# A change to a kernel

A Trainium2 kernel in raw Bass. Each change is traced through the code before it is run; then its result is given, and at the end why.

## The kernel

This version passes the check below. Parts that the changes do not touch are left out, as marked.

~~~python
import concourse.bass as bass
from concourse import mybir
from contextlib import ExitStack
def preact_conv_token_attention(
    nc, x, conv_w, conv_b, bn_g, bn_b, bn_m, bn_v, w_qkvT, b_qkv, w_oT, b_o, ln1_g, ln1_b,
    w1T, b1, w2T, b2, ln2_g, ln2_b, pos, const, out,
):
    f32, bf16, fp16, u32 = mybir.dt.float32, mybir.dt.bfloat16, mybir.dt.float16, mybir.dt.uint32
    ALU, ACT, AX = mybir.AluOpType, mybir.ActivationFunctionType, mybir.AxisListType.X
    B, C, H, _ = x.shape
    HW = H * H
    NB = 128 // C
    G = B // NB
    NH, HD = 8, C // 8
    K, HALF = 192, 96
    KS, DIL = 7, 5
    U = 30
    RQ, BLKS, BW = 30, 6, 5 * H
    XI, RT, RING = 4, 7, 40
    IW = RQ * H
    OUT_T, CUT = 11, (3 * H, 2 * H)
    FCH, FL = 32, 379
    PADDED = FCH * FL
# ... lines 24 to 30 stand in the diff
    imp_flat = [nc.dram_tensor(f"imp_flat{n}", [NB * PADDED, 1], f32).ap() for n in range(2)]
    parts_dram = nc.dram_tensor("parts_dram", [G, 3, NB, 120, H], bf16).ap()
    ctx = ExitStack()
    with ctx:
        def sb(name, shape, dt=f32):
            return ctx.enter_context(nc.sbuf_tensor(name, shape, dt))
        def pb(name, shape, dt=f32):
            return ctx.enter_context(nc.psum_tensor(name, shape, dt))
        counted = {}
        def raised(name, per=1, step=1):
            s = ctx.enter_context(nc.semaphore(name))
            counted[s.name] = per, step
            return s
        def upto(s, g, k=None):
            per, step = counted[s.name]
            return step * (per * g + (per if k is None else k + 1))
        NCONST = const.shape[1]
        cst = sb("cst", [128, NCONST])
        at = [0]
        def take(p, n):
            v = cst[0:p, at[0]:at[0] + n]
            at[0] += n
            return v
# ... lines 54 to 60 stand in the diff
        row_cols = take(H, 2)
        first_chunk = take(128, NB)
# ... lines 63 to 72 stand in the diff
        wv = sb("wv", [128, 128])
        wo = sb("wo", [128, 128])
        w1 = sb("w1", [128, 2, 128])
        w2 = sb("w2", [128, 64])
        qk_bias = sb("qk_bias", [128, 2])
        b1_col = sb("b1_col", [128, 1])
        rep = sb("rep", [HALF, 7, NB, C])
        bn = sb("bn", [H, 8])
        eps_col = sb("eps_col", [128, 2])
        X = sb("X", [128, XI, IW])
        xt = sb("xt", [112, 4, 512])
        rt = sb("rt", [112, RT, 512])
        imp_b = sb("imp_b", [128, 2 * IW], bf16)
        wgt = sb("wgt", [128, 2, 4 * H])
        res = sb("res", [128, RING * H])
        stats = sb("stats", [128, 28, 6])
        mom = sb("mom", [128, G * NB, 6])
        cvr = sb("cvr", [KS * OUT_T, 2, CW])
        y7 = sb("y7", [H, NB, KS, H])
        yy = sb("yy", [H, NB, H])
        ge = sb("ge", [H, NB, H])
# ... lines 94 to 101 stand in the diff
        eq = sb("eq", [H, NB, H], bf16)
        cg = sb("cg", [H, NB, H], bf16)
        ce = sb("ce", [H, NB, H])
        tot = sb("tot", [H, 8])
        off = sb("off", [H, 16])
        startend = sb("startend", [H, 2 * NB])
        cs = sb("cs", [H, NB, 112], bf16)
        hot_a = sb("hot_a", [H, NB, K], bf16)
        hot = sb("hot", [H, NB, K], bf16)
        im = ce
        parts = sb("parts", [H, 3, NB, H], bf16)
        col = sb("col", [HALF, 8])
        pixf = sb("pixf", [HALF, 3, 8])
        idx = sb("idx", [HALF, 2, 3, 8], u32)
        tok_x = sb("tok_x", [HALF, 2, 8, C])
        tok_pos = sb("tok_pos", [HALF, 8, C])
        tok_imp = sb("tok_imp", [HALF, 8])
        diag = sb("diag", [C, 256])
        tok2 = [sb(f"tok{n}", [HALF, 8, C]) for n in range(2)]
        tok_t = sb("tok_t", [128, K])
        q_t = sb("q_t", [128, K])
        k_t = sb("k_t", [128, K])
        vpad = sb("vpad", [HALF, 2, NB * NH + 3, 8])
        qm = sb("qm", [128, NH, K])
        pr = sb("pr", [HALF, 2, NH, K])
# ... lines 127 to 131 left out
        act_t = sb("act_t", [128, K])
        hid = sb("hid", [128, 2, K])
# ... lines 134 to 137 left out
        cv = pb("cv", [128, 512])
        xb = pb("xb", [128, 512])
        tr = pb("tr", [128, 512])
        ib = pb("ib", [128, 512])
        sc = pb("sc", [128, 2, 512])
        pp = pb("pp", [128, 512])
        ms = pb("ms", [128, 512])
        COUNT, OFFS, TOTS, THR = 440, 468, 476, 484
        cst_in = raised("cst_in", 1, 16)
        ready = raised("ready", 1, 16)
        w_in = raised("w_in", 1, 64)
        dve_set = raised("dve_set", 3)
        bn_rstd = raised("bn_rstd")
        x_in = [raised(f"x_in{i}", 1, 64) for i in range(XI)]
        x_pad = raised("x_pad", 1)
        xt_tr = raised("xt_tr", U)
        xt_cp = raised("xt_cp", U)
        tab_w = [raised(f"tab_w{i}", 1, 16) for i in range(4)]
        var_ok = raised("var_ok", NB)
        rstd_ok = raised("rstd_ok", NB)
        xn_ok = raised("xn_ok", 3 * NB)
        conv_ok = raised("conv_ok", 16)
        cv_cp = raised("cv_cp", 16)
        cv_w = [raised(f"cv_w{i}", NB, 16) for i in range(2)]
        y7_in = [raised(f"y7_in{b}", 1, 32) for b in range(NB)]
        y_ok = raised("y_ok", NB)
        gelu_ok = raised("gelu_ok")
        imp_ok = raised("imp_ok", 2)
# ... lines 166 to 171 stand in the diff
        tsel_ok = raised("tsel_ok")
        tb_ok = raised("tb_ok")
        tot_ok = raised("tot_ok")
        off_ok = raised("off_ok")
        hot_ok = raised("hot_ok")
        pick_ok = raised("pick_ok")
        im_ok = raised("im_ok")
        part_ok = raised("part_ok")
        parts_w = raised("parts_w", 1, 16)
        idx_ok = raised("idx_ok")
        tok_in = raised("tok_in", 1, 24 * 16)
        diag_ok = raised("diag_ok")
        rep_ok = raised("rep_ok")
        tok_ok = raised("tok_ok")
        tokt_ok = raised("tokt_ok")
        tokt_cp = raised("tokt_cp")
        qkv_ok = raised("qkv_ok")
        qk_cp = raised("qk_cp", 2)
        v_cp = raised("v_cp")
        qm_ok = raised("qm_ok", 4 * NB)
        s_ok = raised("s_ok", 32)
        least_ok = raised("least_ok", 32)
        e_ok = raised("e_ok", 32)
# ... lines 195 to 202 left out
        wo_ok = raised("wo_ok")
        v1_ok = raised("v1_ok")
        r1_ok = raised("r1_ok")
        t1_ok = raised("t1_ok")
        t1_tr = raised("t1_tr")
        t1_cp = raised("t1_cp")
        h_ok = raised("h_ok")
        h_cp = raised("h_cp")
        ff_ok = raised("ff_ok")
        v2_ok = raised("v2_ok")
        r2_ok = raised("r2_ok")
        t2_ok = raised("t2_ok")
        scat = raised("scat", 1, 8 * 16)
        rt_in = [raised(f"rt_in{i}", 1, 16) for i in range(RT)]
        ib_in = [raised(f"ib_in{i}", 2, 48) for i in range(2)]
        pad_w = raised("pad_w", 1, 64)
        rt_tr = raised("rt_tr", U)
        ib_ok = raised("ib_ok", U)
        wgt_ok = raised("wgt_ok", U)
        res_ok = raised("res_ok", U)
        fin_ok = raised("fin_ok", U)
        out_w = [raised(f"out_w{i}", 1, 64) for i in range(4)]
        own = {e: ctx.enter_context(nc.semaphore(f"own_{e}")) for e in ("dve", "act", "pool")}
# ... lines 226 to 233 stand in the diff
        SLOTS = range(INTO, U * G + BACK + 1)
        TWO_BANKS = next(g for g in range(G + 1) if U * g + BACK > U * (G - 1) + INTO + U - 1)
        def back_bank(g, u):
            return xb if g >= TWO_BANKS and u % 2 else tr
        def at(slot, first, n=1):
            g, k = (slot - first) // U, (slot - first) % U
            return [(g, k)] if k < n and 0 <= g < G else []
        def images(slot, first, n=1):
            return [(g, b, slot - first - U * g - BASE[b]) for g in range(G) for b in range(NB)
                    if 0 <= slot - first - U * g - BASE[b] < n]
        score_at, turn_at, value_at, mask_at = {}, {}, {}, {}
        for v, at0 in enumerate((0, 5, 12, 17)):
            for d, ks in enumerate(((0, 1), (2,), (3, 4), (5,), (6, 7))):
                score_at[at0 + d] = [8 * v + k for k in ks]
            for d, ks in enumerate(((0, 1), (2,), (3,), (4, 5), (6, 7))):
                turn_at[at0 + 3 + d] = [8 * v + k for k in ks]
            for d in range(4):
                value_at[at0 + 6 + d] = (2 * v + d // 2, d % 2)
                if v:
                    mask_at[at0 - 2 + d] = 4 * v + d
        rounds = [[] for _ in range(U)]
        round_end = {}
        for b in range(NB):
# ... lines 257 to 286 left out
        def _(sp):
# ... lines 288 to 314 left out
            sp.dma_start(conv_rows[:, KS * OUT_T * CW:CBLK], zrow[0:2 * NB, 0:CBLK - KS * OUT_T * CW]).then_inc(pad_w, 16)
# ... lines 316 to 329 left out
            def imp_parts_in(g, b):
# ... lines 331 to 335 left out
                elif g:
# ... lines 337 to 347 left out
            def round_out(g, r):
# ... lines 349 to 352 left out
                sp.dma_start(conv_rows[2 * b + q, 0:KS * OUT_T * CW].rearrange("(p x) -> p x", x=CW), cvr[:, q, :]
                             ).then_inc(cv_w[q], 16)
            def taps_in(g, b):
# ... lines 356 to 361 left out
                for q in range(2):
                    taps = conv_rows[2 * b + q].rearrange("(k x) -> k x", k=KS)[:, 0:55 * (H + 15)]
                    sp.dma_start(y7[55 * q:55 * q + 55, b], taps.rearrange("k (p r) -> p k r", r=H + 15)[:, :, 0:H]
# ... lines 365 to 371 left out
            def flat_load(g):
                sp.wait_ge(imp_w, upto(imp_w, g))
                sp.wait_ge(pad_w, upto(pad_w, 0))
                if g:
                    sp.wait_ge(cnt_ok, upto(cnt_ok, g - 1))
                sp.dma_start(flat[:], imp_flat[g % 2].rearrange("(p f) o -> p (f o)", f=FL)).then_inc(flat_in, 16)
# ... lines 378 to 385 left out
            for s in SLOTS:
# ... lines 387 to 413 left out
                for g, n in at(s, IMP_IN):
                    imp_load(g)
                for g, n in at(s, PARTS_OUT):
# ... lines 417 to 421 left out
        def _(pe):
            mm = nc.tensor.matmul
            def unit_in(g, u):
                n = U * g + u
                for b in range(NB):
                    if (RQ * b) // 4 == u:
                        m = NB * g + b
                        pe.wait_ge(x_in[m % XI], upto(x_in[m % XI], m // XI))
                if g == 0 and u >= 2:
                    pe.wait_ge(xt_cp, upto(xt_cp, 0, n - 2))
                elif g:
                    pe.wait_ge(xt_cp, upto(xt_cp, 0, n - 1))
                if u == 0:
                    pe.wait_ge(x_pad, upto(x_pad, 0))
                bank = tr if g == 0 and u % 2 else xb
                for r in range(4):
                    b, k = divmod(4 * u + r, RQ)
                    last = nc.tensor.transpose(bank[0:H, 128 * r:128 * r + 128], X[:, (NB * g + b) % XI, H * k:H * k + H], ident)
                last.then_inc(xt_tr, 1)
            def conv_part(g, r, first, last_z):
                b, q, half = r // 4, r // 2 % 2, r % 2
                m = NB * g + b
                if first == 0:
                    if r:
                        pe.wait_ge(cv_cp, upto(cv_cp, g, r - 1))
                    elif g:
                        pe.wait_ge(cv_cp, upto(cv_cp, g - 1))
                for z in range(first, last_z):
# ... lines 450 to 456 stand in the diff
            searched, backed, backed_xb = [], [], []
            sc_read, pp_read, ms_read = ([], []), [], []
            def count(g, k):
# ... lines 460 to 466 stand in the diff
                bank = back_bank(g, u)
                if bank is tr:
                    for value in backed[-1:]:
                        pe.wait_ge(res_ok, value)
                    for value in searched[-1:]:
                        pe.wait_ge(small_rd, value)
                    backed.append(upto(res_ok, g, u))
                else:
                    pe.wait_ge(xt_cp, upto(xt_cp, G - 1))
                    for value in backed_xb[-1:]:
                        pe.wait_ge(res_ok, value)
                    backed_xb.append(upto(res_ok, g, u))
                pe.wait_ge(rt_in[n % RT], upto(rt_in[n % RT], n // RT))
                for r in range(4):
                    last = nc.tensor.transpose(bank[:, H * r:H * r + H], rt[0:H, n % RT, 128 * r:128 * r + 128], ident[0:H, 0:H])
                last.then_inc(rt_tr, 1)
            def spread(g, u):
                for b in range(NB):
                    if (RQ * b) // 4 == u:
                        pe.wait_ge(ib_in[b % 2], upto(ib_in[b % 2], g, b // 2))
                if u:
                    pe.wait_ge(wgt_ok, upto(wgt_ok, g, u - 1))
                elif g:
                    pe.wait_ge(wgt_ok, upto(wgt_ok, g - 1))
                at0 = 4 * H * u % (2 * IW)
                mm(ib[:, 0:4 * H], bones[:], imp_b[:, at0:at0 + 4 * H], start=True, stop=True).then_inc(ib_ok, 1)
            def thresholds(g):
                for value in backed[-1:]:
                    pe.wait_ge(res_ok, value)
                searched.append(upto(small_rd, g, TOPK_STEPS))
                pe.wait_ge(tsel_ok, upto(tsel_ok, g))
                mm(tr[0:H, THR:THR + NB], ones[:, 0:H], tsel[:], start=True, stop=True).then_inc(tb_ok, 1)
            def offsets(g):
                for value in backed[-1:]:
                    pe.wait_ge(res_ok, value)
                searched.append(upto(small_rd, g))
                pe.wait_ge(tot_ok, upto(tot_ok, g))
                mm(tr[0:H, OFFS:OFFS + 8], tri, tot[:], start=True, stop=True)
                mm(tr[0:H, TOTS:TOTS + 8], ones[0:H, 0:H], tot[:], start=True, stop=True).then_inc(off_ok, 1)
            def pick(g):
# ... lines 507 to 511 left out
                for half in range(2):
                    for b in range(NB):
                        last = mm(sc[0:HALF, half, 112 * b:112 * b + 112], hot[:, b, HALF * half:HALF * half + HALF],
                                  cs[:, b, :], start=True, stop=True)
                last.then_inc(pick_ok, 1)
            def moments_spread(g):
# ... lines 518 to 521 left out
                mm(pp[0:HALF, 0:256], ones[0:C, 0:HALF], diag[:], start=True, stop=True).then_inc(rep_ok, 1)
# ... lines 523 to 529 left out
            def project(g):
# ... lines 531 to 538 left out
                mm(sc[:, 0, 0:K], wq[:], tok_t[:], start=True, stop=True)
                mm(sc[:, 1, 0:K], wk[:], tok_t[:], start=True, stop=True)
                for half in range(2):
                    last = mm(ms[0:HALF, 128 * half:128 * half + 128], tok_t[:, HALF * half:HALF * half + HALF], wv[:],
                              start=True, stop=True)
                last.then_inc(qkv_ok, 1)
            def scores(g, k):
# ... lines 546 to 553 left out
                for h in range(2):
                    last = mm(sc[0:HALF, k % 2, K * h:K * h + K], qm[:, 2 * pair + h, HALF * half:HALF * half + HALF],
# ... lines 556 to 568 left out
            def values(g, unit):
# ... lines 570 to 576 left out
                for hh in range(2):
                    for kh in range(2):
                        for q in range(4):
                            h = 4 * hh + q
                            last = mm(ms[32 * q:32 * q + 32, HALF * hh:HALF * hh + HALF], vpad[:, kh, NH * b + h:NH * b + h + 4, :].rearrange("p h d -> p (h d)"),
# ... lines 582 to 596 left out
            def mix_out(g):
                pe.wait_ge(oa_cp, upto(oa_cp, g))
                ms_read.append((v1_ok, upto(v1_ok, g)))
                for half in range(2):
                    last = mm(ms[0:HALF, 128 * half:128 * half + 128], act_t[:, HALF * half:HALF * half + HALF], wo[:],
# ... lines 602 to 611 left out
            def feed_in(g):
# ... lines 613 to 616 left out
                for pair in range(2):
                    last = mm(sc[:, 1, K * pair:K * pair + K], w1[:, pair, :], act_t[:], start=True, stop=True)
                last.then_inc(h_ok, 1)
            def feed_last(g):
                pe.wait_ge(h_cp, upto(h_cp, g))
                ms_read.append((v2_ok, upto(v2_ok, g)))
                for half in range(2):
                    for pair in range(2):
                        last = mm(ms[0:HALF, 128 * half + 64 * pair:128 * half + 64 * pair + 64],
# ... lines 626 to 628 left out
            for s in SLOTS:
# ... lines 630 to 651 left out
                for g, n in at(s, MASKS):
                    thresholds(g)
                for g, n in at(s, RANKS):
# ... lines 655 to 672 left out
                for g, n in at(s, SEARCH, TOPK_STEPS):
                    count(g, n)
                for g, n in at(s, 0, U):
                    for part in rounds[n][1:2]:
                        conv_part(g, part[0], part[1], part[2])
                for g, n in at(s, SCORES, U):
                    if n in value_at:
                        (values_turn if value_at[n][1] else values)(g, value_at[n][0])
                for g, n in at(s, PICK):
                    pick(g)
                for g, n in at(s, MIX):
                    mix(g)
        @block.scalar
        def _(act):
            mine = [0]
            A = nc.scalar.activation
            def link(ins):
                mine[0] += 1
                ins.then_inc(own["act"], 1)
                act.wait_ge(own["act"], mine[0])
            def unit_in(g, u):
                n = U * g + u
                act.wait_ge(xt_tr, upto(xt_tr, g, u))
                if n >= 4:
                    act.wait_ge(tab_w[n % 4], upto(tab_w[n % 4], n // 4 - 1))
                else:
# ... lines 699 to 704 stand in the diff
                if half == 0 and (g or b):
                    act.wait_ge(cv_w[q], upto(cv_w[q], 0, NB * g + b - 1))
                rows = cvr[:, q, :].rearrange("p (r j) -> p r j", j=H + 15)[:, 3 * half:5 if half else 3, 15:H + 15]
                nc.scalar.copy(rows, cv[0:KS * OUT_T, 0:CUT[half]].rearrange("p (r j) -> p r j", j=H)).then_inc(cv_cp, 1)
            def importance(g):
                act.wait_ge(y_ok, upto(y_ok, g))
                link(A(ge[:].rearrange("p b j -> p (b j)"), yy[:].rearrange("p b j -> p (b j)"), ACT.Gelu,
                       scale=bn[:, 5:6], bias=bn[:, 6:7]))
                A(ge[:], ge[:], ACT.Exp, scale=-1.0).then_inc(gelu_ok, 1)
            def unit_back(g, u):
                n = U * g + u
                act.wait_ge(ib_ok, upto(ib_ok, g, u))
                if n >= 2:
                    act.wait_ge(res_ok, upto(res_ok, 0, n - 2))
                for b, at0, w in spans(u):
                    last = A(wgt[:, n % 2, at0:at0 + w], ib[:, at0:at0 + w], ACT.Identity, scale=mom[:, NB * g + b, 2:3],
                             bias=eps_col[:, 1:2])
                last.then_inc(wgt_ok, 1)
            def embed(g):
                act.wait_ge(tokt_ok, upto(tokt_ok, g))
                nc.scalar.copy(tok_t[:], pp[:, 0:K]).then_inc(tokt_cp, 1)
            def project(g):
                act.wait_ge(qkv_ok, upto(qkv_ok, g))
# ... lines 728 to 730 left out
                A(q_t[:], sc[:, 0, 0:K], ACT.Identity, scale=-HD ** -0.5, bias=qk_bias[:, 0:1]).then_inc(qk_cp, 1)
                A(k_t[:], sc[:, 1, 0:K], ACT.Identity, bias=qk_bias[:, 1:2]).then_inc(qk_cp, 1)
            def exps(g, k):
# ... lines 734 to 737 left out
                elif pair == 0 and g:
                    act.wait_ge(pt_tr, upto(pt_tr, g - 1))
                for h in range(2):
                    last = A(pr[:, unit % 2, 2 * pair + h, :], sc[0:HALF, k % 2, K * h:K * h + K], ACT.Exp,
                             scale=-1.0, bias=least[:, k % 2, h:h + 1])
                last.then_inc(e_ok, 1)
            def turn(g, k):
# ... lines 745 to 748 left out
                elif k % 4 == 0 and g:
# ... lines 750 to 752 left out
            def values(g, unit):
# ... lines 754 to 756 left out
                elif g:
                    act.wait_ge(ot_tr, upto(ot_tr, g - 1))
                nc.scalar.copy(o_t[:], ms[:, 0:2 * HALF].rearrange("p (a q) -> p a q", a=2)).then_inc(ot_cp, 1)
            def mix(g):
                act.wait_ge(oa_tr, upto(oa_tr, g))
                nc.scalar.copy(act_t[:], ms[:, 256:256 + K]).then_inc(oa_cp, 1)
            def feed(g):
                act.wait_ge(t1_tr, upto(t1_tr, g))
                nc.scalar.copy(act_t[:], ms[:, 256:256 + K]).then_inc(t1_cp, 1)
            def feed_in(g):
                act.wait_ge(h_ok, upto(h_ok, g))
                A(hid[:].rearrange("p a q -> p (a q)"), sc[:, 1, 0:2 * K], ACT.Relu, bias=b1_col[:]).then_inc(h_cp, 1)
            for m in range(1, XI):
                for s in range(4):
                    load_x(act, m, s)
            for s in SLOTS:
                if s == 24:
                    act.wait_ge(ready, 16 * NL)
                    link(nc.scalar.mul(qk_bias[:, 0:1], qk_bias[:, 0:1], -HD ** -0.5))
                for g, n in at(s, INTO, U):
                    unit_in(g, n)
                for g, n in at(s, SCORES, U):
                    for k in turn_at.get(n, [])[0:1]:
                        turn(g, k)
                for g, n in at(s, SCORES, U):
                    for k in score_at.get(n, [])[0:1]:
                        exps(g, k)
                for g, n in at(s, BACK - 1, U):
                    unit_back(g, n)
                for g, n in at(s, SCORES, U):
                    for k in turn_at.get(n, [])[1:2]:
                        turn(g, k)
                for g, n in at(s, SCORES, U):
                    for k in score_at.get(n, [])[1:2]:
                        exps(g, k)
# ... lines 792 to 797 stand in the diff
                for g, n in at(s, MIX):
                    mix(g)
                for g, n in at(s, MIX + 3):
                    feed(g)
                for g, n in at(s, MIX + 4):
                    feed_in(g)
                for g, n in at(s, EMBED + 2):
                    embed(g)
                for g, n in at(s, EMBED + 3):
                    project(g)
                for g, n in at(s, GELU):
                    importance(g)
        @block.gpsimd
        def _(pool):
            gp = nc.gpsimd
            mine = [0]
            def link(ins):
                mine[0] += 1
                ins.then_inc(own["pool"], 1)
                pool.wait_ge(own["pool"], mine[0])
            def normalise(g, b, part):
                m = NB * g + b
                if part == 0:
                    pool.wait_ge(var_ok, upto(var_ok, g, b))
# ... lines 822 to 826 left out
                gp.tensor_scalar(v, v, mom[:, m, 3:4], mom[:, m, 2:3], ALU.add, ALU.mult).then_inc(xn_ok, 1)
            def split(g, n):
# ... lines 829 to 832 left out
                if n < 2:
                    link(gp.tensor_copy(parts[:, n], im[:]))
                    link(gp.tensor_tensor(im[:], im[:], parts[:, n], ALU.subtract))
# ... lines 836 to 851 left out
            def masked(g, j):
# ... lines 853 to 857 left out
                for h in range(2 * pair, 2 * pair + 2):
                    last = gp.tensor_scalar(qm[:, h, :], q_t[:], head_mask[:, NH * b + h:NH * b + h + 1], 1.0, ALU.mult, ALU.mult)
                last.then_inc(qm_ok, 1)
            def finish(g, u):
                pool.wait_ge(res_ok, upto(res_ok, g, u))
                first = 4 * H * ((U * g + u) % (RING // 4))
                for b, at0, w in spans(u):
                    v = res[:, first + at0:first + at0 + w]
                    last = gp.tensor_scalar(v, v, 1.0, mom[:, NB * g + b, 0:1], ALU.mult, ALU.add)
# ... lines 867 to 873 left out
            for s in SLOTS:
# ... lines 875 to 891 left out
                for g, n in at(s, GATHER, 12):
# ... lines 893 to 896 left out
                for k in range(3):
                    for g, n in at(s, SPLIT[k]):
# ... lines 899 to 903 left out
        def _(dve):
            v = nc.vector
            mine = [0]
            def post(ins):
                mine[0] += 1
                ins.then_inc(own["dve"], 1)
            def sync():
                dve.wait_ge(own["dve"], mine[0])
            def link(ins):
                post(ins)
                sync()
            CHUNKS = (0, 460, 918, 1376, 1834, 2292, 2750, 3026, 3300)
            def piece(m, n):
                if n == 0:
                    dve.wait_ge(x_in[m % XI], upto(x_in[m % XI], m // XI))
                p = 128 if n < 6 else 64
                lo, hi = CHUNKS[n], CHUNKS[n + 1]
                post(v.bn_stats(stats[0:p, n, :], X[0:p, m % XI, lo:hi]))
            def moments(m):
                sync()
                post(v.tensor_copy(stats[0:C, 8:16, :], stats[C:2 * C, 0:8, :]))
                post(v.tensor_copy(stats[0:C, 16:22, :], stats[2 * C:3 * C, 0:6, :]))
                post(v.tensor_copy(stats[0:C, 22:28, :], stats[3 * C:4 * C, 0:6, :]))
                sync()
                link(v.bn_aggr(mom[0:C, m, 0:2], stats[0:C].rearrange("p a b -> p (a b)")))
                post(v.tensor_scalar(mom[0:C, m, 3:4], mom[0:C, m, 0:1], -1.0, None, ALU.mult))
                post(v.tensor_scalar(mom[0:C, m, 4:5], mom[0:C, m, 1:2], EPS, None, ALU.add))
                sync()
                post(v.tensor_copy(mom[C:2 * C, m, :], mom[0:C, m, :]))
# ... lines 933 to 957 stand in the diff
                dve.wait_ge(small_rd, upto(small_rd, g, TOPK_STEPS))
                dve.wait_ge(imp_in, upto(imp_in, g))
                if g:
                    dve.wait_ge(part_ok, upto(part_ok, g - 1))
                for b in range(NB):
                    post(v.tensor_scalar(gt[:, b], imp[:, b], tb[:, b:b + 1], None, ALU.is_gt))
                    post(v.tensor_scalar(eq[:, b], imp[:, b], tb[:, b:b + 1], None, ALU.is_equal))
                sync()
                for b in range(NB):
                    post(v.tensor_tensor_scan(cg[:, b], gt[:, b], zrow[:], 0.0, ALU.add, ALU.add))
                    post(v.tensor_tensor_scan(ce[:, b], eq[:, b], zrow[:], 0.0, ALU.add, ALU.add))
                sync()
                link(v.tensor_copy(tot[:, 0:NB], cg[:, :, H - 1]))
                v.tensor_copy(tot[:, NB:2 * NB], ce[:, :, H - 1]).then_inc(tot_ok, 1)
            def find_ranks(g):
                dve.wait_ge(off_ok, upto(off_ok, g))
                post(v.tensor_copy(off[:, 0:8], tr[0:H, OFFS:OFFS + 8]))
                v.tensor_scalar(off[:, 8:12], tr[0:H, TOTS:TOTS + 4], -1.0, float(K), ALU.mult, ALU.add).then_inc(small_rd, 1)
                dve.wait_ge(small_rd, upto(small_rd, g))
                for b in range(NB):
                    post(v.tensor_scalar(ce[:, b], ce[:, b], off[:, 4 + b:5 + b], off[:, 8 + b:9 + b], ALU.add, ALU.min))
                post(v.tensor_tensor(off[:, 12:16], off[:, 4:8], off[:, 8:12], ALU.min))
                sync()
                for b in range(NB):
                    post(v.scalar_tensor_tensor(cs[:, b, 0:H], cg[:, b], off[:, b:b + 1], ce[:, b], op0=ALU.add, op1=ALU.add))
                post(v.tensor_tensor(startend[:, 0:NB], off[:, 0:4], off[:, 12:16], ALU.add))
                sync()
                post(v.tensor_copy(startend[:, NB:2 * NB], cs[:, :, H - 1]))
            def find_hot(g):
                sync()
                for b in range(NB):
                    post(v.tensor_scalar(hot_a[:, b], iota_k, startend[:, b:b + 1], None, ALU.is_ge))
                sync()
                for b in range(NB - 1):
                    post(v.scalar_tensor_tensor(hot[:, b], iota_k, startend[:, NB + b:NB + b + 1], hot_a[:, b],
                                                op0=ALU.is_lt, op1=ALU.mult))
                v.scalar_tensor_tensor(hot[:, NB - 1], iota_k, startend[:, 2 * NB - 1:2 * NB], hot_a[:, NB - 1],
                                       op0=ALU.is_lt, op1=ALU.mult).then_inc(hot_ok, 1)
            def find_rest(g):
# ... lines 997 to 999 left out
                v.scalar_tensor_tensor(im[:].rearrange("p b j -> p (b j)"), gt[:].rearrange("p b j -> p (b j)"), 0.5,
                                       imp[:].rearrange("p b j -> p (b j)"), op0=ALU.is_lt, op1=ALU.mult).then_inc(im_ok, 1)
            def find_index(g, half):
                dve.wait_ge(pick_ok, upto(pick_ok, g))
                sync()
                for b in range(NB):
                    k = NB * half + b
                    post(v.tensor_scalar(junk[0:HALF, H * b:H * b + H], sc[0:HALF, half, 112 * b:112 * b + H], slot_col[:, half:half + 1], None,
                                         ALU.is_le, ALU.add, accum_out=col[:, k:k + 1]))
# ... lines 1009 to 1011 left out
                for half in range(2):
# ... lines 1013 to 1015 left out
                    post(v.scalar_tensor_tensor(pixf[:, 2, ks], rows, float(H), col[:, ks], op0=ALU.mult, op1=ALU.add))
                    post(v.scalar_tensor_tensor(pixf[:, 0, ks], col[:, ks], 480.0, offs, op0=ALU.mult, op1=ALU.add))
                sync()
                post(v.tensor_tensor(pixf[:, 0], pixf[:, 0], tab_base, ALU.add))
                post(v.tensor_tensor(pixf[:, 1], pixf[:, 2], imp_base, ALU.add))
# ... lines 1021 to 1027 left out
            def importance(g, n):
# ... lines 1029 to 1031 left out
                link(v.tensor_scalar(yy[:, b], ge[:, b], 1.0, None, ALU.add))
                v.reciprocal(ge[:, b], yy[:, b]).then_inc(imp_ok, 1)
            def diagonals(g):
                eye = ident[0:C, 0:C].unsqueeze(1).to_broadcast([C, NB, C])
                for half, kind in enumerate((0, 2)):
                    last = v.tensor_tensor(diag[:, 128 * half:128 * half + 128].rearrange("p (b c) -> p b c", c=C), eye,
                                           mom[0:C, NB * g:NB * g + NB, kind].unsqueeze(2).to_broadcast([C, NB, C]), ALU.mult)
# ... lines 1039 to 1041 left out
            def embed(g):
# ... lines 1043 to 1051 left out
                for half in range(2):
                    ks = slice(NB * half, NB * half + NB)
                    post(v.tensor_tensor(tok[:, ks], tok[:, ks], r, ALU.mult))
                sync()
                link(v.tensor_tensor(tok[:], tok[:], tok_imp[:].unsqueeze(2).to_broadcast([HALF, 8, C]), ALU.mult))
                v.tensor_tensor(tok[:], tok[:], tok_pos[:], ALU.add).then_inc(tok_ok, 1)
            def value_rows(g):
                dve.wait_ge(qkv_ok, upto(qkv_ok, g))
                for half in range(2):
                    last = v.tensor_tensor(vpad[:, half, 0:NB * NH, 0:HD],
                                           ms[0:HALF, 128 * half:128 * half + 128].rearrange("p (h d) -> p h d", d=HD),
                                           rep[:, 0].rearrange("p b (h d) -> p (b h) d", d=HD), ALU.add)
# ... lines 1064 to 1066 left out
            def least_of(g, k):
# ... lines 1068 to 1070 left out
                elif g:
                    dve.wait_ge(e_ok, upto(e_ok, g - 1))
                v.tensor_reduce(least[:, k % 2], sc[0:HALF, k % 2, 0:2 * K].rearrange("p (h q) -> p h q", q=K),
                                AX, ALU.min).then_inc(least_ok, 1)
            def values(g, unit):
# ... lines 1076 to 1078 left out
                link(v.reciprocal(rden[:].rearrange("p a h -> p (a h)"), o[:, :, HD]))
                v.tensor_tensor(o_tok[:, half, b].rearrange("p (h d) -> p h d", d=HD), o[:, :, 0:HD],
                                rden[:].rearrange("p a h -> p (a h)").unsqueeze(2).to_broadcast([HALF, NH, HD]),
                                ALU.mult).then_inc(o_ok, 1)
            halves = slice(0, NB), slice(NB, 2 * NB)
            def norm_first(y, bias, res_in, out_v):
                for half in range(2):
                    post(v.tensor_tensor(out_v[:, halves[half]], y[:, halves[half]], rep[:, bias], ALU.add))
                sync()
                link(v.tensor_tensor(out_v[:], out_v[:], res_in[:], ALU.add))
                link(v.reduce_sum(rs[:, 0, :], out_v[:], AX))
                link(v.tensor_scalar(rs[:, 0, :], rs[:, 0, :], 1.0 / C, None, ALU.mult))
                link(v.tensor_tensor(out_v[:], out_v[:], rs[:, 0, :].unsqueeze(2).to_broadcast([HALF, 8, C]), ALU.subtract))
                link(v.tensor_tensor(sq[:], out_v[:], out_v[:], ALU.mult))
                link(v.reduce_sum(rs[:, 3, :], sq[:], AX))
                return v.tensor_scalar(rs[:, 1, :], rs[:, 3, :], 1.0 / C, EPS, ALU.mult, ALU.add)
            def norm_last(gain, shift, out_v):
                link(v.tensor_tensor(out_v[:], out_v[:], rs[:, 2, :].unsqueeze(2).to_broadcast([HALF, 8, C]), ALU.mult))
                for half in range(2):
                    post(v.tensor_tensor(out_v[:, halves[half]], out_v[:, halves[half]], rep[:, gain], ALU.mult))
                sync()
                post(v.tensor_tensor(out_v[:, halves[0]], out_v[:, halves[0]], rep[:, shift], ALU.add))
                return v.tensor_tensor(out_v[:, halves[1]], out_v[:, halves[1]], rep[:, shift], ALU.add)
            def unit_back(g, u):
# ... lines 1103 to 1108 left out
                first = 4 * H * (n % (RING // 4))
                for b, at0, w in spans(u):
                    last = v.scalar_tensor_tensor(res[:, first + at0:first + at0 + w], back_bank(g, u)[:, at0:at0 + w],
                                                  mom[:, NB * g + b, 0:1], wgt[:, n % 2, at0:at0 + w],
                                                  op0=ALU.subtract, op1=ALU.mult)
                    if at0 + w < 4 * H:
                        post(last)
                last.then_inc(res_ok, 1)
            for w in (ms, imp_b, w_conv, wq, wk, wv, wo, w1, w2, y7, vpad, zrow, xt, mom, cvr, rs):
                post(v.memset(w[:], 0.0))
            post(v.memset(eps_col[:, 0:1], -0.5))
            post(v.memset(eps_col[:, 1:2], 1.0))
            sync()
            v.memset(X[64:128, :, 5 * BW:IW], 0.0).then_inc(x_pad, 1)
            v.memset(vpad[:, :, 0:NB * NH, HD:HD + 1], 1.0).then_inc(dve_set, 1)
            for n in range(8):
                piece(0, n)
            moments(0)
            dve.wait_ge(cst_in, upto(cst_in, 0))
            dve.wait_ge(w_in, upto(w_in, 0))
            for z in range(8):
                for s in range(4):
                    low = 4 * (z // 4 * 2 + z % 4) + s - OUT_T * (z // 4) - 3
# ... lines 1132 to 1140 stand in the diff
            v.tensor_copy(bones[:], bones_f).then_inc(dve_set, 1)
            for s in SLOTS:
                if s == 26:
                    dve.wait_ge(ready, 16 * NL)
                    link(v.tensor_scalar(bn[:, 7:8], bn[:, 4:5], EPS, None, ALU.add))
                    v.tensor_tensor(bn[:, 6:7], bn[:, 0:1], bn[:, 3:4], ALU.subtract).then_inc(dve_set, 1)
                if s == 29:
                    dve.wait_ge(bn_rstd, upto(bn_rstd, 0))
# ... lines 1149 to 1163 stand in the diff
                            piece(NB * g + b, k)
                for g, n in at(s, SCORES, U):
                    if n in value_at and value_at[n][1]:
                        values(g, value_at[n][0])
                for b in range(NB):
                    for g, n in at(s, SUM[b]):
                        importance_sum(g, b)
                for g, n in at(s, GELU + 1):
                    importance(g, 0)
                    importance(g, 1)
                for g, n in at(s, MASKS - 1):
                    find_first(g)
                for g, n in at(s, MASKS):
                    find_masks(g)
                for g, n in at(s, RANKS):
                    find_ranks(g)
                for g, n in at(s, RANKS + 1):
                    find_hot(g)
                for g, n in at(s, INDEX):
                    find_index(g, 0)
                    find_index(g, 1)
                for g, n in at(s, REST):
                    find_rest(g)
# ... lines 1187 to 1202 left out
                for g, n in at(s, MIX + 6):
                    dve.wait_ge(r2_ok, upto(r2_ok, g))
                    link(norm_last(5, 6, rb))
                    v.tensor_tensor(rb[:], rb[:], tok_x[:, g % 2], ALU.add).then_inc(t2_ok, 1)
# ... lines 1207 to 1209 left out
def constants(H, C, NB, NH, K):
# ... lines 1211 to 1217 left out
    return np.concatenate([wide(a) for a in (
        np.eye(128), np.ones((128, 128)), rows[:, None] < rows[None, :], p[:, None] // 32 == p[None, :] // 32,
        (p[:, None] // (C // NH)) == np.arange(NB * NH)[None, :], np.tile(np.arange(K), (H, 1)),
# ... lines 1221 to 1256 left out
~~~

## The check

Each version is built for the chip and then run in the instruction-level simulator with its race detector on. The run must end, and the outputs must be finite and agree with the reference within bounds. A version can fail by a data race, a semaphore race, a deadlock, NaN or inf, wrong values, a read of memory that it has not written, or a refusal by the build. The simulator fills memory that was never written with NaN and refuses most reads of bytes that still belong to an earlier tile. The race detector takes semaphore waits and drains, with what follows from them, as order. Queue order serves between TensorE's matmuls and transposes, except in the row-tile case below; on another engine it does not order a compute instruction's write after an earlier compute instruction's read, whatever the distance. It also counts as data races, when nothing orders them, two engines on one PSUM bank and 32-partition quadrant, reads included; two matmuls from different row tiles of one tiling mode into one bank and quadrant; and two Pool instructions in which different Q7 cores both read or both write the same 16 partitions, the cores being counted from each operand's start partition. A wait on an engine's compute instruction covers its earlier compute instructions. Most reads of SBUF or PSUM bytes last written under another tensor's name are refused, padding included.

## Change 1, to the kernel above

~~~diff
--- before.py
+++ after.py
@@ -24,7 +24,8 @@
     CW, CBLK = 5 * (H + 15), 7 * (55 * (H + 15) + 5)
     BASE, TALL = (0, 8, 15, 23), (8, 7, 8, 7)
     EPS = 1e-5
-    TOPK_STEPS = 25
+    SIGN_STEPS, EXACT_STEPS = 24, 2
+    TOPK_STEPS = SIGN_STEPS + EXACT_STEPS
     table = [nc.dram_tensor(f"table{n}", [112 * NB * RQ * 4, C], f32).ap() for n in range(G)]
     table_jn = [t.rearrange("(j x) c -> j (x c)", j=112) for t in table]
     conv_rows = nc.dram_tensor("conv_rows", [NB * 2, CBLK], f32).ap()
@@ -54,7 +55,7 @@
         ident = take(128, 128)
         ones = take(128, 128)
         tri = take(H, H)
-        blk_f = take(128, 128)
+        blk = take(128, 128)
         head_mask = take(128, NB * NH)
         iota_k = take(H, K)
         slot_col = take(HALF, 2)
@@ -63,10 +64,9 @@
         tab_base = take(HALF, 8)
         imp_base = take(HALF, 8)
         bones_f = take(128, 128)
-        blk = sb("blk", [128, 128], fp16)
         bones = sb("bones", [128, 128], bf16)
         zrow = sb("zrow", [H, H])
-        w_conv = sb("w_conv", [128, 8, 128])
+        w_conv = sb("w_conv", [128, 8, KS * OUT_T])
         w_small = sb("w_small", [128, KS, KS])
         wq = sb("wq", [128, 128])
         wk = sb("wk", [128, 128])
@@ -94,8 +94,9 @@
         imp = sb("imp", [H, NB, H])
         flat = sb("flat", [128, FL])
         th = sb("th", [128, 4])
-        cnt = sb("cnt", [128, 1], fp16)
+        cnt = sb("cnt", [128, 1])
         tsel = sb("tsel", [128, NB])
+        act_junk = sb("act_junk", [128, FL], bf16)
         junk = sb("junk", [128, 4 * H], bf16)
         tb = sb("tb", [H, NB])
         gt = sb("gt", [H, NB, H], bf16)
@@ -166,6 +167,7 @@
         imp_w = raised("imp_w", 1, 16)
         flat_in = raised("flat_in", 1, 16)
         imp_in = raised("imp_in", 1, 16)
+        th_ok = raised("th_ok", TOPK_STEPS)
         cnt_ok = raised("cnt_ok", TOPK_STEPS)
         cnt_sum = raised("cnt_sum", TOPK_STEPS)
         small_rd = raised("small_rd", TOPK_STEPS + 2)
@@ -226,8 +228,8 @@
         block = ctx.enter_context(nc.Block())
         LOAD, INTO, MOMENTS, NORMAL = -21, -11, -5, (-3, -2, -1)
         TAPS, SUM, GELU, IMP_OUT, FLAT = (10, 17, 25, 31), (13, 20, 28, 33), 34, 36, 38
-        SEARCH, IMP_IN, MASKS, RANKS, PICK, INDEX = 40, 58, 65, 66, 68, 69
-        GATHER, REST, SPLIT, PARTS_OUT = 70, 74, (80, 84, 86), 90
+        SEARCH, IMP_IN, MASKS, RANKS, PICK, INDEX = 40, 58, 66, 67, 69, 70
+        GATHER, REST, SPLIT, PARTS_OUT = 71, 75, (80, 84, 86), 90
         EMBED, SCORES = 84, 88
         MIX, SCATTER, BACK = SCORES + 27, SCORES + 34, SCORES + 40
         IMPB = (BACK - 3, BACK + 1, BACK + 9, BACK + 16)
@@ -450,7 +452,7 @@
                     blk_in = 2 * q + z
                     pe.wait_ge(xn_ok, upto(xn_ok, g, 3 * b + blk_in // 2))
                     at0 = BW * blk_in + CUT[0] * half
-                    last = mm(cv[:, 0:CUT[half]], w_conv[:, 4 * q + z],
+                    last = mm(cv[0:KS * OUT_T, 0:CUT[half]], w_conv[:, 4 * q + z],
                               X[:, m % XI, at0:at0 + CUT[half]], start=z == 0, stop=z == 3)
                 if last_z == 4:
                     last.then_inc(conv_ok, 1)
@@ -460,7 +462,7 @@
                 for value in backed[-1:]:
                     pe.wait_ge(res_ok, value)
                 pe.wait_ge(cnt_ok, upto(cnt_ok, g, k))
-                mm(tr[:, COUNT + k:COUNT + k + 1], blk[:], cnt[:], start=True, stop=True).then_inc(cnt_sum, 1)
+                mm(tr[:, COUNT + k:COUNT + k + 1], blk, cnt[:], start=True, stop=True).then_inc(cnt_sum, 1)
                 searched.append(upto(small_rd, g, k))
             def unit_back(g, u):
                 n = U * g + u
@@ -699,6 +701,11 @@
                     act.wait_ge(dve_set, upto(dve_set, 0, 0))
                 bank = tr if g == 0 and u % 2 else xb
                 nc.scalar.copy(xt[0:H, n % 4, :], bank[0:H, :]).then_inc(xt_cp, 1)
+            def count(g, k):
+                act.wait_ge(th_ok, upto(th_ok, g, k))
+                if k == 0:
+                    act.wait_ge(flat_in, upto(flat_in, g))
+                A(act_junk[:], flat[:], ACT.Sign, bias=th[:, 0:1], accum_out=cnt[:]).then_inc(cnt_ok, 1)
             def round_copy(g, r):
                 b, q, half = r // 4, r // 2 % 2, r % 2
                 act.wait_ge(conv_ok, upto(conv_ok, g, r))
@@ -792,6 +799,8 @@
                 for g, n in at(s, SCORES, U):
                     if n in value_at and value_at[n][1] == 0:
                         values(g, value_at[n][0])
+                for g, n in at(s, SEARCH, SIGN_STEPS):
+                    count(g, n)
                 for g, n in at(s, 0, U):
                     if n in round_end:
                         round_copy(g, round_end[n])
@@ -933,25 +942,36 @@
                 post(v.tensor_copy(mom[2 * C:3 * C, m, :], mom[0:C, m, :]))
                 sync()
                 v.tensor_copy(mom[3 * C:4 * C, m, :], mom[0:C, m, :]).then_inc(var_ok, 1)
-            def count(g, k):
-                if k == 0:
-                    dve.wait_ge(flat_in, upto(flat_in, g))
-                    link(v.memset(th[:, 0:1], 0.4375 + 0.5))
-                v.tensor_scalar(junk[:, 0:FL], flat[:], th[:, 0:1], None, ALU.is_ge, ALU.add, accum_out=cnt[:]).then_inc(cnt_ok, 1)
+            LOW, ALL = 0.4375, FCH * FL
+            def begin(g):
+                if g:
+                    dve.wait_ge(cnt_sum, upto(cnt_sum, g - 1))
+                v.memset(th[:, 0:1], -(LOW + 0.5)).then_inc(th_ok, 1)
             def refine(g, k):
                 dve.wait_ge(cnt_sum, upto(cnt_sum, g, k))
                 step = 2.0 ** -(k + 1)
+                v.tensor_scalar(th[:, 1:2], tr[:, COUNT + k:COUNT + k + 1], 2 * K - ALL - 0.5, -step, ALU.is_ge, ALU.mult
+                                ).then_inc(small_rd, 1)
+                dve.wait_ge(small_rd, upto(small_rd, g, k))
+                if k < SIGN_STEPS - 1:
+                    v.scalar_tensor_tensor(th[:, 0:1], th[:, 1:2], step / 2, th[:, 0:1], op0=ALU.add, op1=ALU.add).then_inc(th_ok, 1)
+                else:
+                    link(v.scalar_tensor_tensor(th[:, 2:3], th[:, 1:2], step, th[:, 0:1], op0=ALU.add, op1=ALU.add))
+                    link(v.tensor_scalar(th[:, 2:3], th[:, 2:3], -1.0, None, ALU.mult))
+                    v.tensor_scalar(th[:, 3:4], th[:, 2:3], step, None, ALU.add).then_inc(th_ok, 1)
+            def count(g, k):
+                dve.wait_ge(th_ok, upto(th_ok, g, k))
+                v.tensor_scalar(junk[:, 0:FL], flat[:], th[:, 3:4], None, ALU.is_ge, ALU.add, accum_out=cnt[:]).then_inc(cnt_ok, 1)
+            def settle(g, k):
+                dve.wait_ge(cnt_sum, upto(cnt_sum, g, k))
+                step = 2.0 ** -k
                 v.tensor_scalar(th[:, 1:2], tr[:, COUNT + k:COUNT + k + 1], K - 0.5, step, ALU.is_ge, ALU.mult).then_inc(small_rd, 1)
                 dve.wait_ge(small_rd, upto(small_rd, g, k))
-                if k < TOPK_STEPS - 2:
-                    link(v.scalar_tensor_tensor(th[:, 0:1], th[:, 1:2], -step / 2, th[:, 0:1], op0=ALU.add, op1=ALU.add))
-                elif k == TOPK_STEPS - 2:
-                    link(v.scalar_tensor_tensor(th[:, 2:3], th[:, 1:2], -step, th[:, 0:1], op0=ALU.add, op1=ALU.add))
-                    link(v.tensor_scalar(th[:, 0:1], th[:, 2:3], step / 2, None, ALU.add))
-                else:
-                    link(v.tensor_tensor(th[:, 3:4], th[:, 1:2], th[:, 2:3], ALU.add))
+                link(v.tensor_tensor(th[:, 2:3], th[:, 1:2], th[:, 2:3], ALU.add))
+                if k < TOPK_STEPS - 1:
+                    v.tensor_scalar(th[:, 3:4], th[:, 2:3], step / 2, None, ALU.add).then_inc(th_ok, 1)
             def find_first(g):
-                v.tensor_scalar(tsel[:], first_chunk, th[:, 3:4], None, ALU.mult).then_inc(tsel_ok, 1)
+                v.tensor_scalar(tsel[:], first_chunk, th[:, 2:3], None, ALU.mult).then_inc(tsel_ok, 1)
             def find_masks(g):
                 dve.wait_ge(tb_ok, upto(tb_ok, g))
                 v.tensor_copy(tb[:], tr[0:H, THR:THR + NB]).then_inc(small_rd, 1)
@@ -1132,9 +1152,8 @@
                     t0, t1 = max(0, low), min(OUT_T - 1, low + KS - 1)
                     if t0 <= t1 and 4 * (z // 4 * 2 + z % 4) + s < 2 * OUT_T:
                         q = slice(C * s, C * s + C)
-                        taps = w_conv[q, z, 0:KS * OUT_T].rearrange("p (k t) -> p k t", t=OUT_T)
+                        taps = w_conv[q, z].rearrange("p (k t) -> p k t", t=OUT_T)
                         post(v.tensor_copy(taps[:, :, t0:t1 + 1], w_small[q, :, t0 - low:t1 - low + 1]))
-            post(v.tensor_copy(blk[:], blk_f))
             for b in range(NB):
                 post(v.tensor_copy(cs[:, b, 110:112], row_cols))
             sync()
@@ -1149,15 +1168,19 @@
                     dve.wait_ge(dve_set, upto(dve_set, 0, 2))
                     link(v.tensor_tensor(bn[:, 5:6], bn[:, 1:2], bn[:, 7:8], ALU.mult))
                     link(v.tensor_scalar(bn[:, 6:7], bn[:, 6:7], bn[:, 5:6], bn[:, 2:3], ALU.mult, ALU.add))
-                for g, n in at(s, SEARCH, TOPK_STEPS):
-                    count(g, n)
+                for g, n in at(s, SEARCH):
+                    begin(g)
+                for g, n in at(s, SEARCH + SIGN_STEPS, EXACT_STEPS):
+                    count(g, SIGN_STEPS + n)
                 for g, n in at(s, BACK, U):
                     unit_back(g, n)
                 for g, n in at(s, SCORES, U):
                     for k in score_at.get(n, [])[0:2]:
                         least_of(g, k)
-                for g, n in at(s, SEARCH, TOPK_STEPS):
+                for g, n in at(s, SEARCH, SIGN_STEPS):
                     refine(g, n)
+                for g, n in at(s, SEARCH + SIGN_STEPS, EXACT_STEPS):
+                    settle(g, SIGN_STEPS + n)
                 for g, b, n in images(s, INTO, 6):
                     if g or b:
                         for k in ((0, 1), (2,), (3,), (4,), (5,), (6, 7))[n]:
~~~

### Trace

1. The hunks, in order.
- `TOPK_STEPS` goes from 25 to 26, split into 24 sign steps and 2 exact steps.
- `blk` becomes an fp32 slice of `cst`, and its fp16 copy goes.
- `w_conv` narrows from 128 to 77 columns, and the conv matmul output to `cv[0:77]`.
- `cnt` becomes fp32, and `act_junk` [128,379] bf16 is new.
- Semaphore `th_ok` is new, 26 per group.
- MASKS, RANKS, PICK, INDEX, GATHER and REST each move one slot later.
- PE `count` uses `blk` directly.
- ACT gains `count`, issued after its `values` loop.
- DVE gets `begin`, `refine`, `count` and `settle`; `find_first` reads `th[:,2:3]`.
- The `w_conv` fill view and the `blk` copy change, and the DVE slot loop calls the new functions.

2. Do the increments of `th_ok` total 26 per group? `begin` gives 1. `refine` k=0..22 gives 23 through the `if` branch, and k=23 gives 1. `settle(24)` gives 1, and `settle(25)` fails `k < TOPK_STEPS - 1` and gives none. The sum is 26, so the last wait, `upto(th_ok, g, 25)`, is met.

3. `small_rd` has 28 per group: 24 from `refine`, 2 from `settle`, one each from `find_masks` and `find_ranks`. `find_masks` waits index 26, the 27th increment, which is its own. Columns COUNT+0..25 are 440..465, below OFFS=468. `cnt_ok` is raised by ACT for k<24 and by DVE for 24 and 25. DVE's `count(24)` waits `th_ok` index 24, raised after `cnt_sum` 23, which follows ACT's last increment. The two raisers are therefore ordered.

4. Can `cnt`, `th` or `act_junk` be overwritten early? Each next write of `cnt` follows `th_ok`, which follows `cnt_sum` of the previous matmul. `th[:,0:1]` is rewritten only after ACT's read, through `cnt_ok`, PE and `cnt_sum`. ACT's writes of `act_junk` follow one another through that same loop. `flat` is reloaded after `upto(cnt_ok, g - 1)`, whose last increment follows every ACT read.

5. Arithmetic. Without ties, the sum of signs is 2·count − ALL, so the test `2 * K - ALL - 0.5` matches count ≥ K. `th` holds −t; at k=0 step=0.5, and a yes gives −0.5+0.25=−0.25, raising t by a quarter. At k=23 `th[:,2:3]` becomes −t − step·yes + step, and its negation is the lower end of the interval. `settle(24)` adds 2^-24 and `settle(25)` 2^-25. The values are sensible.

6. Operands. The matmul of `count` has fp32 on both sides. `w_conv[q, z]` is [32,77], which splits into 7×11. `cv` is read only on `0:KS * OUT_T`, the partitions now written. `blk` comes from `cst`, as `ident` and `tri` do; the PE's wait for `cst_in` is not printed.

7. ACT now sits in the search loop, so its program order matters. Its slot body runs: unit_in, turns, exps, unit_back, turns, exps, then `values(g, value_at[n][0])` where `value_at[n][1] == 0`, then `count(g, n)`. The PE's slot body runs `count(g, n)`, then the second conv part, and only then `values` for the same n. Can both be due in one slot?

8. `value_at` even entries are n = 6, 8, 11, 13, 18, 20, 23, 25, at slots 30g'+88+n. For g'=0 these are 94, 96, 99, 101, 106, 108, 111, 113. ACT's counts run in slots 30g+40..30g+63: group 0 in 40..63, group 1 in 70..93, group 2 in 100..123. Groups 0 and 1 miss every one. Slot 101 holds group 2's k=1 and group 0's n=13, which is unit 3.

9. In slot 101 ACT's `values(0, 3)` copies `ms[:, 0:2 * HALF]`, which PE `values(0, 3)` fills with its matmuls. Its exact wait is in left-out lines 754-756, but a correct copy must wait for that product. PE `values(0, 3)` stands behind PE `count(2, 1)`, which has `pe.wait_ge(cnt_ok, upto(cnt_ok, g, k))`. That increment comes from ACT `count(2, 1)`, behind ACT `values(0, 3)`. ACT and PE wait on each other for ever. In the earlier version DVE raised `cnt_ok` near the head of its slot, so this cycle did not exist.

10. This needs G ≥ 3. B is not printed. The search for `TWO_BANKS` solves 30g+128 > 30G−12, giving g ≥ G−4; choosing between banks by group is useful only for G > 4, which suggests a long pipeline.

11. Do the slid slots hold another conflict? PICK=69 writes both halves of `sc`, and INDEX=70 has DVE read both. For group 1, pick is in slot 99 and find_index in slot 100. Group 0's scores in slot 100 are n=12, and `score_at[12]` is [16, 17]. Previously pick and index fell on n=10 and n=11, where `score_at` has no entry; that gap is now half lost.

12. In slot 100 DVE runs `least_of(0, 16)` before `find_index(1, 0)`. `least_of` reads `sc[0:HALF, 0, ...]` after scores 16. Scores 16 must overwrite pick's columns of `sc`, so they must wait for find_index's read; the guard is in left-out lines 546-553, with `sc_read` as its record. With that guard, DVE waits for PE scores, and PE for a DVE instruction behind that wait. Without it, the scores would overwrite `sc` before it is read. This needs only G ≥ 2 and comes one slot before step 9's cycle.

13. The other shifts are mild. `find_first` at MASKS−1=65 follows `settle(25)` in slot 65, after its linked write of `th[:,2:3]`. `thresholds` waits for `tsel_ok` in slot 66. GATHER covers 71..82; the lines it meets are left out.

14. Weighing. The bookkeeping of semaphores and the arithmetic hold. Two cycles do not depend on timing: DVE against PE over `sc` in slot 100, then ACT against PE over `cnt_ok` in slot 101. Both follow from fixed program order, with the unseen waits being those the data needs. A race over `sc` is the lesser possibility, if scores lack the guard. The forecast is a hang.

Verdict before the run: it deadlocks (chance of passing: 5 in 100).

### Result

The version deadlocked.

~~~text
DeadlockException: Deadlock detected!
simulate(): machine quiescent with 13 timeline(s) still parked — deadlock:
  Core 0: DVE waits for PE, PE waits for DVE.
  Core 0: DVE is stuck at I-18412 (EventSemaphore, just before kernel.py:1093): s_ok (Sem157) is 16 and must be >= 17. PE I-3759 (Matmult, kernel.py:557) would add 1, but comes 1 instruction after I-3758, where PE is stuck; 239 more instructions would add to it.
  Core 0: PE is stuck at I-3758 (Matmult, kernel.py:557): idx_ok (Sem146) is 1 and must be >= 2. DVE I-18446 (TensorCopy, kernel.py:1044) would add 1, but comes 24 instructions after I-18412, where DVE is stuck; 6 more instructions would add to it.
  Core 0: ACT is stuck at I-12180 (EventSemaphore, just before kernel.py:748): least_ok (Sem158) is 16 and must be >= 17. DVE I-18413 (TensorReduce, kernel.py:1093) would add 1, but comes 1 instruction after I-18412, where DVE is stuck; 239 more instructions would add to it.
  Core 0: PL is stuck at I-15655 (EventSemaphore, just after kernel.py:868): idx_ok (Sem146) is 1 and must be >= 2. DVE I-18446 (TensorCopy, kernel.py:1044) would add 1, but comes 24 instructions after I-18412, where DVE is stuck; 6 more instructions would add to it.
  Core 0: SP is stuck at I-594 (DMACopy, kernel.py:324): xt_cp (Sem111) is 112 and must be >= 113. ACT I-12193 (TensorCopy, kernel.py:703) would add 1, but comes 9 instructions after I-12180, where ACT is stuck; 127 more instructions would add to it.
~~~

## Trying a fix

Step 12 found this: `DVE` awaits `s_ok` 17, `PE` awaits `idx_ok` 2, due 24 instructions after DVE's stop. `PICK` and `INDEX` need 68 and 69, the slots without scores. Steps 7 to 9 found the hidden ACT cycle: `count` must precede `values`.

~~~diff
--- before.py
+++ after.py
@@ -229,6 +229,6 @@
         LOAD, INTO, MOMENTS, NORMAL = -21, -11, -5, (-3, -2, -1)
         TAPS, SUM, GELU, IMP_OUT, FLAT = (10, 17, 25, 31), (13, 20, 28, 33), 34, 36, 38
-        SEARCH, IMP_IN, MASKS, RANKS, PICK, INDEX = 40, 58, 66, 67, 69, 70
-        GATHER, REST, SPLIT, PARTS_OUT = 71, 75, (80, 84, 86), 90
+        SEARCH, IMP_IN, MASKS, RANKS, PICK, INDEX = 40, 58, 66, 67, 68, 69
+        GATHER, REST, SPLIT, PARTS_OUT = 70, 74, (80, 84, 86), 90
         EMBED, SCORES = 84, 88
         MIX, SCATTER, BACK = SCORES + 27, SCORES + 34, SCORES + 40
@@ -797,9 +797,9 @@
                     for k in score_at.get(n, [])[1:2]:
                         exps(g, k)
+                for g, n in at(s, SEARCH, SIGN_STEPS):
+                    count(g, n)
                 for g, n in at(s, SCORES, U):
                     if n in value_at and value_at[n][1] == 0:
                         values(g, value_at[n][0])
-                for g, n in at(s, SEARCH, SIGN_STEPS):
-                    count(g, n)
                 for g, n in at(s, 0, U):
                     if n in round_end:
~~~

Group 1's pick and index return to slots 98 and 99, where `score_at` has no entry for n=10 and 11. `find_hot` shares slot 68 with `pick`, but waits only on earlier DVE work. ACT now raises `cnt_ok` before waiting for the values product, so PE can pass its own `count`. Left-out waits around turns, and guards on the narrower margins, remain the risk, as do values and races that the early stop hid. A pass is likelier than not. Chance of passing: 80 in 100.

The patched version passed the check.

The pass confirms that the two edits together clear the stop; it does not prove the ACT reorder alone, which rests partly on ACT's left-out `values` wait, and the patched version was not run on a chip. It cures the fault and gives up the slot between `find_hot` and `pick`. "the slots without scores": n=22 to 29 have none either. "must precede": PE could instead issue `values` before `count`.

## Why change 1 failed

An in-order engine cannot reach an increment that stands behind its own blocked wait. This rule comes from the code and the message. The earlier kernel has the same order of calls, but its pick and index fell on n=10 and n=11, where `score_at` has no entry.

A chip would hang too: the Trainium skill's page on debugging hangs names unsatisfiable semaphore waits as a cause.

The trace in hindsight. The forecast of a hang was right, and step 12 decided it.

Step 12 left open the guard in left-out lines. The `idx_ok` wait settles that it exists, so the race over `sc` weighed in step 14 falls away. Step 10 guessed at a long pipeline: 1 + 1 + 6 increments of `idx_ok` give G = 8, as do 240 of `xt_cp` at 30 a group.

Step 9's second cycle, ACT against PE in slot 101, rested partly on ACT's left-out wait. No run showed it, as the machine stopped over slot 100 first. The patched version does not have it: ACT's `count` now stands before `values`.

To carry over. When a pipeline stage of one group slides to another slot or moves to another engine, list what other groups do in that slot on each engine. Then check that no engine waits for a result whose producer needs an increment issued later on that same engine.
